# A change to a kernel

A Trainium2 kernel in raw Bass. Each change is traced through the code before it is run; then its result is given, and at the end why.

## The inputs

From the reference program:

~~~python
kernel_name = 'mk_gnn_resnorm_d1_gnn_r8_fce729'
_drawn_inputs = setup_inputs
def setup_inputs(seed: int=0):
    np.random.seed(seed)
    _w = jnp.asarray
    def _rec_inputs():
        import jax
        import jax.numpy as jnp
        _gk = jax.random.key(seed)
        x = -8.776e-05 + 1 * jax.random.normal(jax.random.fold_in(_gk, 1), (6250, 512), jnp.float32)
        _s = jax.random.randint(jax.random.fold_in(_gk, 2), (50000,), 0, 6250, jnp.int32)
        _d = jax.random.randint(jax.random.fold_in(_gk, 3), (50000,), 0, 6250, jnp.int32)
        _loop = jnp.arange(6250, dtype=jnp.int32)
        src = jnp.concatenate([_s, _d, _loop])
        dst = jnp.concatenate([_d, _s, _loop])
        _o = jnp.argsort(dst, stable=True)
        src = src[_o]
        dst = dst[_o]
        return (x, src, dst)
    x, src, dst = _rec_inputs()
    def _L0_gnn_setup():
        import jax, jax.numpy as jnp
        import numpy as np
        N_NODES = 1250
        N_EDGES = 20000
        D_IN = 512
        D_HID = 512
        D_OUT = 512
        def _gcn_norm(edge_index, n_nodes):
            loop = jnp.arange(n_nodes, dtype=edge_index.dtype)
            src = jnp.concatenate([edge_index[0], loop])
            dst = jnp.concatenate([edge_index[1], loop])
            deg = jax.ops.segment_sum(jnp.ones_like(dst, dtype=jnp.float32), dst, num_segments=n_nodes)
            dinv = jnp.where(deg > 0, jax.lax.rsqrt(jnp.maximum(deg, 1.0)), 0.0)
            norm = dinv[src] * dinv[dst]
            return (src, dst, norm)
        def _gcn_conv(x, W, b, src, dst, norm, n_nodes):
            xw = x @ W
            msg = xw[src] * norm[:, None]
            out = jax.ops.segment_sum(msg, dst, num_segments=n_nodes)
            return out + b
        key = jax.random.key(seed)
        ks = jax.random.split(key, 8)
        x = jax.random.normal(ks[0], (N_NODES, D_IN), dtype=jnp.float32)
        edge_index = jax.random.randint(ks[1], (2, N_EDGES), 0, N_NODES, dtype=jnp.int64)
        def glorot(k, fan_in, fan_out):
            s = jnp.sqrt(6.0 / (fan_in + fan_out))
            return jax.random.uniform(k, (fan_in, fan_out), dtype=jnp.float32, minval=-s, maxval=s)
        W1 = glorot(ks[2], D_IN, D_HID)
        W2 = glorot(ks[3], D_HID, D_OUT)
        W3 = glorot(ks[4], D_OUT, D_OUT)
        b1 = jnp.zeros((D_HID,), jnp.float32)
        b2 = jnp.zeros((D_OUT,), jnp.float32)
        b3 = jnp.zeros((D_OUT,), jnp.float32)
        return {'x': x, 'edge_index': edge_index, 'W1': W1, 'b1': b1, 'W2': W2, 'b2': b2, 'W3': W3, 'b3': b3}
    _L0_gnn_all = _L0_gnn_setup()
    _L0_gnn_in = {k: v for k, v in _L0_gnn_all.items() if k in ('W1', 'b1', 'W2', 'b2', 'W3', 'b3')}
    del _L0_gnn_all
    return {'x': x, 'src': src, 'dst': dst, 'L0_gnn_W1': _L0_gnn_in['W1'], 'L0_gnn_b1': _L0_gnn_in['b1'], 'L0_gnn_W2': _L0_gnn_in['W2'], 'L0_gnn_b2': _L0_gnn_in['b2'], 'L0_gnn_W3': _L0_gnn_in['W3'], 'L0_gnn_b3': _L0_gnn_in['b3']}
def setup_inputs(seed=0):
    import zlib
    import numpy as np
    out = dict(_drawn_inputs(seed))
    spreads = {'L0_gnn_b1': (0.0, 0.1), 'L0_gnn_b2': (0.0, 0.1), 'L0_gnn_b3': (0.0, 0.1)}
    factors = {}
    for name, (base, spread) in spreads.items():
        noise = np.random.default_rng([zlib.crc32(name.encode()), seed]).standard_normal(out[name].shape)
        drawn = base * np.exp(spread * noise) if base else spread * noise
        out[name] = jnp.asarray(drawn.astype(out[name].dtype))
    for name, factor in factors.items():
        out[name] = (out[name] * factor).astype(out[name].dtype)
    return out
~~~

## The kernel

This version passes the check below. Parts that the changes do not touch are left out, as marked.

~~~python
from contextlib import ExitStack
import concourse.bass as bass
from concourse import mybir
F32 = mybir.dt.float32
I32 = mybir.dt.int32
F32R = mybir.dt.float32r
BF16 = mybir.dt.bfloat16
U8 = mybir.dt.uint8
ALU = mybir.AluOpType
ACT = mybir.ActivationFunctionType
AX = mybir.AxisListType
P = 128
EPS = 1e-5
LAYERS = 3
CPQ = 4
# ... lines 16 to 18 left out
CPW = 3
CPG = CPW * CPQ
RING_QUADS = 5
# ... lines 22 to 27 stand in the diff
ASLOTS = 5
WIDE_SLOTS = 3
WINDOW = 8
# ... lines 31 to 39 left out
def gcn_three_layers_resnorm(nc, x, src, dst, W1, b1, W2, b2, W3, b3, out):
    N, D = x.shape
    E = src.shape[0]
    FB = D // P
    TILES = -(-N // P)
    LAST = N - (TILES - 1) * P
    LIST_STEPS = -(-E // (P * CPS))
    LIST_GROUPS = LIST_STEPS * CPS // LPG
    LIST_CHUNKS = LIST_STEPS * CPS
    ROW_BLOCKS = -(-LIST_CHUNKS // P)
    COLS = ROW_BLOCKS * P
# ... lines 51 to 54 left out
    X_BATCH = 4
# ... lines 56 to 58 left out
    X_BATCHES = (TILES - 1) // X_BATCH
# ... lines 60 to 65 left out
    EDGES = E - N
# ... lines 67 to 78 stand in the diff
    ALL_QUADS = len(QUAD)
    GROUP_AT = [sum(layer < l for layer, own in GROUP) for l in range(LAYERS + 1)]
    QUAD_AT = [sum(GROUP[g][0] < l for g, a in QUAD) for l in range(LAYERS + 1)]
    QUADS_TO = [sum(h <= g for h, a in QUAD) for g in range(ALL_GROUPS)]
    LAYER_QUADS = [QUAD_AT[l + 1] - QUAD_AT[l] for l in range(LAYERS)]
    DENSE_QUADS = LAYER_QUADS[1]
    BLOCKS = (TILES - 1) // BLOCK + 1
    UNITS = BLOCKS * DENSE
    WINDOWS = DENSE * P // WINDOW
    WPT = P // WINDOW
    WIN_BLOCKS = -(-WINDOWS // P)
# ... lines 90 to 97 stand in the diff
    RING = STORE_QUADS * CPQ
    LOOP_TILES = TILES - 2
# ... lines 100 to 110 left out
    UNIT_QUAD = [unit_quads(layer) for layer in range(LAYERS)]
    def load_quads(quads):
        at = [-1] * (BLOCK + 1)
# ... lines 114 to 117 left out
    LOAD_QUAD = [load_quads(quads) for quads in UNIT_QUAD]
# ... lines 119 to 124 stand in the diff
        return [k for k in range(TILES) if SPLIT_QUAD[layer][k] == q]
# ... lines 126 to 140 stand in the diff
    SHARE = -(-E // P)
# ... lines 142 to 161 left out
    assert (TILES - 1) % BLOCK == 0 and DENSE > 3 * BLOCK - 2 and YSLOTS == 2 * BLOCK and WINDOWS <= 512 and WIDTH <= 512
# ... lines 163 to 168 stand in the diff
    y_dram = [nc.dram_tensor(f"y{l}_dram", [TILES * P, D], F32, kind="Internal").ap() for l in range(LAYERS)]
    with ExitStack() as ctx:
        def sb(name, shape, dt):
            return ctx.enter_context(nc.sbuf_tensor(name, shape, dt))
        def sem(name):
            return ctx.enter_context(nc.semaphore(name))
        acc = sb("acc", [P, (TILES + 1) * D], F32)
        kept = sb("kept", [P, 2, COLS], I32)
        src_idx = kept[:, 0, :]
        lo_f = kept[:, 1, :].bitcast(F32)
        idx_stage = sb("idx_stage", [P, CPS], I32)
# ... lines 180 to 186 stand in the diff
        place_iota = sb("place_iota", [P, P], F32)
# ... lines 188 to 193 left out
        near_at = sb("near_at", [P, SHARE // NEAR], F32)
# ... lines 195 to 201 stand in the diff
        deg = sb("deg", [P, 3, TILES], F32)
        ln = sb("ln", [P, 12], F32)
# ... lines 204 to 223 stand in the diff
        x_sb = w2_sb[:, 0, :]
        turned_sb = w2_sb[:, 1, :]
# ... lines 226 to 307 left out
        y_parts = [rows.rearrange("p (c n) -> p c n", c=2)
# ... lines 309 to 314 stand in the diff
        assert len(y_rows) == len(y_parts) == YSLOTS and ASLOTS * a_words + y_words <= spare_words
        cut_extra, cut_spare = cutter(extra, extra_words), cutter(spare, spare_words)
# ... lines 317 to 319 left out
        v_hot = cut_extra(2 * 2 * WIDTH // 2).bitcast(BF16).rearrange("p (b h n) -> p b h n", b=2, h=2)
        lo_hot = cut_spare(2 * 2 * P // 2).bitcast(BF16).rearrange("p (b h n) -> p b h n", b=2, h=2)
# ... lines 322 to 330 left out
        before_win = cut_extra(P)
# ... lines 332 to 337 stand in the diff
        line_from = kept[:, :, :].rearrange("p k n -> p (k n)").bitcast(F32)
# ... lines 339 to 343 left out
        ps = ctx.enter_context(nc.psum_tensor("ps", [P, 8, 512], F32))
        ORDER_BANK, TURN_BANK, PRODUCT_BANK, DEG_BANK = 4, 4, 5, 7
        LAST_TURN_BANKS, LAST_PRODUCT_BANK = (4, 6), 2
# ... lines 347 to 354 stand in the diff
# ... lines 355 to 370 left out
        low_spread = sem("low_spread")
# ... lines 372 to 376 left out
        w_loaded = sem("w_loaded")
        x_all_loaded = sem("x_all_loaded")
        dve_done = sem("dve_done")
# ... lines 380 to 396 left out
        y0_stored = sem("y0_stored")
        groups_ready = sem("groups_ready")
# ... lines 399 to 409 left out
        added = sem("added")
        tile_staged = sem("tile_staged")
        tile_turned = sem("tile_turned")
        turn_copied = sem("turn_copied")
        tile_multiplied = sem("tile_multiplied")
        h_ready = sem("h_ready")
        y_ready = sem("y_ready")
# ... lines 417 to 429 left out
        win_values = sem("win_values")
# ... lines 431 to 434 left out
        win_kept = sem("win_kept")
        a_stored = [sem(f"a_stored{k}") for k in range(2)]
# ... lines 437 to 440 left out
# ... lines 441 to 446 stand in the diff
# ... lines 447 to 473 left out
        def units_before(layer, b):
# ... lines 475 to 480 stand in the diff
            return isinstance(v, int) and v == value
        def node_rows(dram, t, a, rows):
            return dram[bass.ds(P * t + a, rows), :]
# ... lines 484 to 487 left out
        def tile_of(t):
            return acc[:, bass.ds(D * t, D)]
        @block.sync
        def _(sp):
# ... lines 492 to 515 left out
            for t, w in ((w2_sb, W2), (w3_sb, W3)):
# ... lines 517 to 523 stand in the diff
            sp.wait_ge(tail_zeroed, 1)
            for a, rows in LAST_PARTS:
                sp.dma_start(acc[a:a + rows, (TILES - 1) * D:TILES * D], x[whole + a:whole + a + rows, :]).then_inc(x_all_loaded, 16)
# ... lines 527 to 537 left out
            def load_and_finish(t):
# ... lines 539 to 543 left out
                for a, rows in parts_of(t):
                    sp.dma_start(node_rows(out, t, a, rows), row_sb[a:a + rows, :]).then_inc(o_stored, 16)
            def tile_work(layer, t):
                if layer < LAYERS - 1:
# ... lines 548 to 553 stand in the diff
                        sp.wait_ge(win_kept, WPT * (t + 1))
                        sp.dma_start(a_dram[P * t:P * (t + 1), :], a_tiles[t % 2]).then_inc(a_stored[t % 2], 16)
# ... lines 556 to 580 left out
            def store_rows(layer, t):
# ... lines 582 to 585 left out
                else:
                    load_x(k + 1)
                    sp.wait_ge(o_ready, k + 1)
                    sp.dma_start(node_rows(out, t, 0, P), row_sb[:, :]).then_inc(o_stored, 16)
# ... lines 590 to 595 stand in the diff
                if layer == 1:
                    for k in range(2):
                        sp.wait_ge(a_stored[k], 16 * ((DENSE + 1 - k) // 2))
                    sp.wait_ge(tile_multiplied, TILES)
                for u in range(ASLOTS):
# ... lines 601 to 606 stand in the diff
# ... lines 607 to 632 left out
            with order_holds(sp):
# ... lines 634 to 640 left out
                for layer in range(LAYERS):
# ... lines 642 to 648 left out
# ... lines 649 to 654 stand in the diff
                for k in range(X_BATCHES):
# ... lines 656 to 661 left out
        def _(pool):
# ... lines 663 to 706 left out
            def gather_quad(n):
# ... lines 708 to 714 left out
                if n == 0:
                    pool.wait_ge(src_ready, 1)
                    pool.wait_ge(groups_ready, 1)
# ... lines 718 to 724 stand in the diff
# ... lines 725 to 754 left out
        def _(pe):
# ... lines 756 to 821 left out
            def weight_step(k):
# ... lines 823 to 835 left out
# ... lines 836 to 842 stand in the diff
# ... lines 843 to 847 left out
            def turn_lines():
# ... lines 849 to 858 left out
                for k in range(CPQ):
# ... lines 860 to 865 stand in the diff
# ... lines 866 to 877 left out
            def place_group(g):
# ... lines 879 to 882 left out
                if g > 0:
                    pe.wait_ge(added, 2 * g)
# ... lines 885 to 893 stand in the diff
            def turn_tile(t):
                pe.wait_ge(tile_staged, t + 1)
                if not is_static(t, 0):
                    pe.wait_ge(turn_copied, t)
# ... lines 898 to 909 stand in the diff
# ... lines 910 to 913 left out
            def turn_windows(k):
# ... lines 915 to 919 left out
# ... lines 920 to 944 stand in the diff
                bank = DENSE_BANKS[n % 2]
# ... lines 946 to 967 left out
# ... lines 968 to 986 stand in the diff
# ... lines 987 to 1036 left out
        def _(act):
# ... lines 1038 to 1064 left out
            def keep_turned(t):
                act.wait_ge(tile_turned, t + 1)
                if not is_static(t, 0):
                    act.wait_ge(tile_multiplied, t)
                act.activation(turned_sb, ps[:, TURN_BANK, :], ACT.Copy).then_inc(turn_copied, 1)
            def scale_rows(layer, t, h=h_sb, turn=None):
                act.wait_ge(h_ready, (layer * TILES + 1) + (t if turn is None else turn))
# ... lines 1072 to 1077 stand in the diff
                if not is_static(t, 0):
# ... lines 1079 to 1093 left out
            def copy_slots(g):
                rows = LAST_ROWS if own_of(g) == GROUPS - 1 else P
                act.wait_ge(summed, QUADS_TO[g])
# ... lines 1097 to 1110 stand in the diff
                    act.wait_ge(y_loaded[n % YSLOTS], 16 * loads_of(n % YSLOTS, layer, tile))
                if slot_users(layer, tile) > 0:
# ... lines 1113 to 1118 stand in the diff
                act.wait_ge(a_loaded[n % ASLOTS], 16 * (n // ASLOTS + 1))
# ... lines 1120 to 1122 left out
            def dense_layer(layer):
# ... lines 1124 to 1130 left out
                for q in range(DENSE_QUADS):
# ... lines 1132 to 1141 left out
                    for t in finished_at(layer, q):
                        if layer == LAYERS - 1:
                            std(TURN_OF[layer][t])
                        else:
                            scale_rows(layer, t, h_sb, TURN_OF[layer][t])
# ... lines 1147 to 1161 stand in the diff
                for k in range(2):
# ... lines 1163 to 1194 left out
        def _(dve):
            count = [0]
            def link(ins):
                count[0] += 1
                ins.then_inc(dve_done, 1)
                dve.wait_ge(dve_done, count[0])
            def mark(ins):
                count[0] += 1
                ins.then_inc(dve_done, 1)
            def caught_up():
                dve.wait_ge(dve_done, count[0])
# ... lines 1206 to 1280 left out
            def check_rest():
# ... lines 1282 to 1289 left out
                mark(dve.tensor_scalar(broken[:, 2:3], broken[:, 2:3], -float(P - 1), None, ALU.add))
# ... lines 1291 to 1299 stand in the diff
                caught_up()
# ... lines 1301 to 1339 left out
            def keep_lines():
# ... lines 1341 to 1348 left out
                dve.tensor_scalar(src_idx[:, 0:CHUNKS], line_vals, (1 << SRC_BITS) - 1, None, ALU.bitwise_and).then_inc(src_ready, 1)
# ... lines 1350 to 1355 stand in the diff
                firsts = ps[:, GROUP_BANK, 0:CHUNKS // CPW]
# ... lines 1357 to 1367 left out
                mark(dve.tensor_copy(slot_place[:, :], slot_i))
# ... lines 1369 to 1374 stand in the diff
                dve.wait_ge(sqrt_done, 1)
# ... lines 1376 to 1403 left out
            def add_group(g, units=0):
# ... lines 1405 to 1409 left out
                if units > 0:
                    dve.wait_ge(dense_added, units)
                own = own_of(g)
# ... lines 1413 to 1425 stand in the diff
            def norm_rows(t, last=None, turn=None):
# ... lines 1427 to 1438 left out
                dve.tensor_tensor(row, row, ps[:, X_BANK, :] if last is None else last_x[last], ALU.add).then_inc(ln_step, 1)
# ... lines 1440 to 1446 stand in the diff
                dve.tensor_scalar(ln[:, 8:9], ln[:, 7:8], EPS, None, ALU.add).then_inc(ln_step, 1)
# ... lines 1448 to 1490 left out
            def value_windows():
# ... lines 1492 to 1511 left out
                dve.tensor_tensor(v_win, v_win, keep_win, ALU.mult).then_inc(win_values, 1)
            def keep_columns(k):
# ... lines 1514 to 1520 stand in the diff
                if w >= 2:
                    dve.wait_ge(win_built, w - 1)
                for h in range(2):
                    at = h * WINDOWS + w
                    dve.tensor_scalar(lo_hot[:, w % 2, h, :], v_iota[:, HALF:HALF + P], lo_cols[:, at:at + 1], None, ALU.is_equal)
# ... lines 1526 to 1539 stand in the diff
                n = TILES * (layer - 1) + tile
# ... lines 1541 to 1546 stand in the diff
                dve.wait_ge(added, 2 * groups)
# ... lines 1548 to 1579 left out
# ... lines 1580 to 1591 stand in the diff
# ... lines 1592 to 1662 left out
def kernel(**inputs):
# ... lines 1664 to 1670 stand in the diff
        arrays[f"in_{name}_dram"] = a
        aps.append(nc.dram_tensor(f"in_{name}_dram", a.shape, mybir.dt.from_np(a.dtype), kind="ExternalInput").ap())
# ... lines 1673 to 1676 left out
~~~

## The check

Each version is built for the chip and then run in the instruction-level simulator with its race detector on. The run must end, and the outputs must be finite and agree with the reference within bounds. A version can fail by a data race, a semaphore race, a deadlock, NaN or inf, wrong values, a read of memory that it has not written, or a refusal by the build. The simulator fills memory that was never written with NaN and refuses most reads of bytes that still belong to an earlier tile.

## Change 1, to the kernel above

~~~diff
--- before.py
+++ after.py
@@ -22,6 +22,12 @@
 STORE_QUADS = 7
 DENSE = 17
 DENSE_SPARE = 700
+EARLY_DENSE = 6
+PAIR = 2
+Y0_SLOTS = 4
+A0_SLOTS = 4
+WIDE0_SLOTS = 2
+BOUNDARY = 3
 FIRST_SOURCE = 16
 BLOCK = 4
 YSLOTS = 8
@@ -67,12 +73,15 @@
     USED = -(-EDGES // P)
     GROUPS = -(-USED // CPG)
     CHUNKS = GROUPS * CPG
-    DENSE_GROUPS = (P * (EDGES // N) * DENSE - DENSE_SPARE) // (P * CPG)
+    def dense_groups(tiles):
+        return (P * (EDGES // N) * tiles - DENSE_SPARE) // (P * CPG)
+    DENSE_GROUPS, EARLY_GROUPS = dense_groups(DENSE), dense_groups(EARLY_DENSE)
     DENSE_EDGES = DENSE_GROUPS * CPG * P
     DENSE_CHUNKS = DENSE_GROUPS * CPG + DENSE
+    EARLY_CHUNKS = EARLY_GROUPS * CPG + EARLY_DENSE
     def quad_chunks(own, a):
         return [c for c in range(own * CPG + a, (own + 1) * CPG, CPW) if c < USED]
-    FIRST = [0, DENSE_GROUPS, DENSE_GROUPS]
+    FIRST = [EARLY_GROUPS, DENSE_GROUPS, DENSE_GROUPS]
     GROUP = [(layer, own) for layer in range(LAYERS) for own in range(FIRST[layer], GROUPS)]
     QUAD = [(g, a) for g, (layer, own) in enumerate(GROUP) for a in range(CPW) if quad_chunks(own, a)]
     ALL_GROUPS = len(GROUP)
@@ -90,8 +99,15 @@
     WIDTH = TILES * WINDOW
     HALF = WIDTH // 2
     TILES_UP = 1 << (TILES - 1).bit_length()
-    WIN_AT = 22
-    WIN_QUADS = LAYER_QUADS[0] - WIN_AT - 4
+    WIN_AT = 11
+    WIN_PACE = 3
+    EARLY_WINDOWS = EARLY_DENSE * WPT
+    REST_AT = WIN_AT + EARLY_WINDOWS // WIN_PACE + 1
+    REST_QUADS = LAYER_QUADS[0] - REST_AT - 6
+    PAIRS0 = (TILES + PAIR - 1) // PAIR
+    UNITS0 = PAIRS0 * EARLY_DENSE
+    UNITS0_FROM = REST_AT + 5
+    UNITS0_TO = LAYER_QUADS[0] - 6 - 3 * EARLY_DENSE
     UNITS_FROM = 2
     UNITS_TO = [0, DENSE_QUADS - 6, DENSE_QUADS - 24]
     LAST_TO = DENSE_QUADS - 3
@@ -119,6 +135,15 @@
     SPLIT_QUAD = [[-1, 0, 0, 1, 1] + [q + 2 for q in quads[BLOCK + 1:]] for quads in LOAD_QUAD]
     BLOCK_OF = [b for b in range(BLOCKS) for _ in block_of(b)]
     LAST_GROUP = [min(GROUPS - 1, (P * (EDGES // N) * (t + 1) + SPARE - 1) // (P * CPG)) for t in range(TILES)]
+    def pair_of(b):
+        return range(PAIR * b, min(PAIR * b + PAIR, TILES))
+    UNIT0_QUAD = [UNITS0_FROM + (UNITS0_TO - UNITS0_FROM) * u // UNITS0 for u in range(UNITS0)]
+    LOAD0_QUAD = [UNITS0_FROM - 4 if b < 2 else UNIT0_QUAD[(b - 1) * EARLY_DENSE - 1] + 1 for b in range(PAIRS0)]
+    SPLIT0_QUAD = [UNITS0_FROM - 2 if b < 2 else LOAD0_QUAD[b] + 1 for b in range(PAIRS0)]
+    def units0_at(q):
+        return [u for u in range(UNITS0) if UNIT0_QUAD[u] == q]
+    def splits0_at(q):
+        return [k for k in range(TILES) if SPLIT0_QUAD[k // PAIR] == q]
     def units_at(layer, q):
         return [u for u in range(UNITS) if UNIT_QUAD[layer][u] == q]
     def splits_at(layer, q):
@@ -126,15 +151,24 @@
     def first_quad(layer, own):
         return QUAD.index((GROUP.index((layer, own)), 0)) - QUAD_AT[layer]
     def finish_quads(layer):
-        dense = DENSE if layer > 0 else 0
-        sparse = [(first_quad(layer, LAST_GROUP[t] + 1) + (2 if layer == 0 else 0), 0, t) for t in range(dense, LOOP_TILES)]
-        return sorted(sparse + [(UNIT_QUAD[layer][UNITS - DENSE + t] + 1, 1, t) for t in range(dense)])
+        if layer > 0:
+            sparse = [(first_quad(layer, LAST_GROUP[t] + 1), 0, t) for t in range(DENSE, LOOP_TILES)]
+            return sorted(sparse + [(UNIT_QUAD[layer][UNITS - DENSE + t] + 1, 1, t) for t in range(DENSE)])
+        ready = sorted([(first_quad(0, LAST_GROUP[t] + 1) + 2, 0, t) for t in range(EARLY_DENSE, LOOP_TILES)]
+                       + [(UNIT0_QUAD[UNITS0 - EARLY_DENSE + t] + 3, 1, t) for t in range(EARLY_DENSE)])
+        found, at = [], -2
+        for q, late, t in ready:
+            at = max(q, at + 2)
+            found.append((at, late, t))
+        return sorted(found)
     FINISH = [finish_quads(layer) for layer in range(LAYERS)]
     TURN_OF = [{t: k for k, (q, late, t) in enumerate(finish)} for finish in FINISH]
     def finished_at(layer, q):
         return [t for at, late, t in FINISH[layer] if at == q]
     def window_quad(w):
-        return WIN_AT + WIN_QUADS * w // WINDOWS
+        if w < EARLY_WINDOWS:
+            return WIN_AT + w // WIN_PACE
+        return REST_AT + REST_QUADS * (w - EARLY_WINDOWS) // (WINDOWS - EARLY_WINDOWS)
     def windows_at(q):
         return [w for w in range(WINDOWS) if window_quad(w) == q]
     LINE_CONSTS = 6
@@ -163,6 +197,9 @@
     assert all(sorted(t for q, late, t in finish) == list(range(LOOP_TILES)) for finish in FINISH)
     assert all(LAST_GROUP[t] + 1 < GROUPS for t in range(LOOP_TILES)) and window_quad(WINDOWS - 1) < LAYER_QUADS[0] - 1
     assert all(q < LAYER_QUADS[layer] for layer in range(LAYERS) for q, late, t in FINISH[layer]) and EARLY[0] >= DENSE
+    assert all(abs(a[0] - b[0]) > 1 for a, b in zip(FINISH[0], FINISH[0][1:])) and len(pair_of(0)) == PAIR and Y0_SLOTS == 2 * PAIR
+    assert all(len(windows_at(q)) <= WIDE0_SLOTS for q in UNIT0_QUAD) and REST_AT + 2 < UNITS0_FROM and (TILES - 1) % PAIR == 0
+    assert 0 < EARLY_GROUPS and (EARLY_GROUPS + BOUNDARY) * CPG >= EARLY_DENSE * (EDGES // N + 1) + BOUNDARY * CPW
     assert FAR > 0 and (P - 2) * SHARE + SHARE + PAIR_REACH <= E and LAST_SHARE < LINE
     lines_dram = nc.dram_tensor("lines_dram", [P * LINE, 1], I32, kind="Internal").ap()
     a_dram = nc.dram_tensor("a_dram", [DENSE * P, TILES * P], U8, kind="Internal").ap()
@@ -180,7 +217,8 @@
         mask = sb("mask", [P, 2, GROUPS], F32)
         own_slot = sb("own_slot", [P, 1], F32)
         group_tile = sb("group_tile", [1, GROUPS], I32)
-        row_sb = sb("row_sb", [P, D], F32)
+        mask0 = sb("mask0", [P, 2, BOUNDARY], F32)
+        first_tiles = sb("first_tiles", [1, BOUNDARY], F32)
         h_sb = sb("h_sb", [P, D], F32)
         ident = sb("ident", [P, P], F32)
         ones = sb("ones", [P, P], F32)
@@ -195,7 +233,7 @@
         share = sb("share", [P, 4], F32)
         line_idx = sb("line_idx", [P, LINE_BLOCKS, PAIRS], I32)
         tile_first = sb("tile_first", [P, TILES], F32)
-        broken = sb("broken", [P, 12], F32)
+        broken = sb("broken", [P, 13], F32)
         unordered = sb("unordered", [1, 1], I32)
         dinv = sb("dinv", [P, TILES], F32)
         dinv_sum = sb("dinv_sum", [P, TILES], F32)
@@ -204,20 +242,24 @@
         with ExitStack() as shared:
             def first(name, shape, dt):
                 return shared.enter_context(nc.sbuf_tensor(name, shape, dt))
+            row_sb = first("row_sb", [P, D], F32)
+            y0_words = first("y0_words", [P, 4, D], F32)
             onehot = first("onehot", [P, STORE_QUADS, CPQ, P], F32)
             ring = first("ring", [P, RING, D], F32)
             w2_sb = first("w2_sb", [P, FB, D], F32)
             w123 = first("w123", [P, FB, D], F32)
             bias = first("bias", [P, LAYERS, D], F32)
         y_words = 2 * D
+        wide0 = sb("wide0", [P, WIDE0_SLOTS, PAIR * P], F32R)
+        y0_rows = sb("y0_rows", [P, 4, D], F32R)
         sb("below_dense", [P, STORE_QUADS * CPQ * P - y_words], F32)
         dense_last = sb("dense_last", [P, y_words], F32R)
         sb("ring_rows", [P, RING_QUADS * CPQ, D], F32)
         dense_first = sb("dense_first", [P, (RING - RING_QUADS * CPQ) * D], F32R)
-        sb("x_rows", [P, D], F32)
+        x_rows = sb("x_rows", [P, D], F32R)
         wide_a = sb("wide_a", [P, WIDE_SLOTS, D], F32R)
         dense_next = sb("dense_next", [P, 3 * y_words], F32R)
-        sb("above_dense", [P, D], F32)
+        above_dense = sb("above_dense", [P, D], F32R)
         assert RING - RING_QUADS * CPQ == 2 * (YSLOTS - 4) and WIDE_SLOTS == FB - 1
         wT, w23, w1_sb = (ring[:, CPS + k * FB:CPS + (k + 1) * FB, :] for k in range(3))
         w3_sb = w123
@@ -309,6 +351,11 @@
                    for rows in [dense_first[:, k * y_words:(k + 1) * y_words] for k in range(4)]
                    + [dense_next[:, k * y_words:(k + 1) * y_words] for k in range(3)] + [dense_last[:, :]]]
         a_slots = [spare[:, k * a_words:(k + 1) * a_words].bitcast(U8) for k in range(ASLOTS)]
+        y0_high = [y0_rows[:, 0, :], y0_rows[:, 2, :], x_rows[:, :], above_dense[:, :]]
+        y0_low = [y0_rows[:, 1, :], y0_rows[:, 3, :], wide_a[:, 1, :], wide_a[:, 2, :]]
+        y0_raw = [y0_words[:, 1, :], y0_words[:, 3, :], w2_sb[:, 2, :], w2_sb[:, 3, :]]
+        a0_slots = [src_idx[:, CHUNKS:CHUNKS + PAIR * P // 4].bitcast(U8)]
+        assert CHUNKS + PAIR * P // 4 <= COLS
         free_rows = y_rows[(TILES * (LAYERS - 1) - 1 - BLOCK) % YSLOTS]
         last_x = [free_rows[:, 0, :], bias[:, 2, :]]
         last_row = [row_sb, free_rows[:, 1, :]]
@@ -332,6 +379,9 @@
         win_sums = cut_spare(2 * DENSE)
         own_tile, own_node, win_first, win_limit = (cut_spare(WIN_BLOCKS) for _ in range(4))
         win_idx = cut_spare(WIN_BLOCKS).bitcast(I32)
+        a0_slots += [before_win[:, k * PAIR * P // 4:(k + 1) * PAIR * P // 4].bitcast(U8) for k in range(2)]
+        a0_slots += [cut_spare(PAIR * P // 4).bitcast(U8)]
+        assert len(a0_slots) == A0_SLOTS and len(y0_low) == Y0_SLOTS and WIDE0_SLOTS * PAIR * P == D
         spare_rows = w1_sb.rearrange("p k n -> p (k n)")
         moving, sign = (spare_rows[:, k * LINE:(k + 1) * LINE].bitcast(I32) for k in range(2))
         owner = spare_rows[:, 0:LINE_BLOCKS * P * PAIRS]
@@ -347,8 +397,9 @@
         LIST_BANK, OWNER_BANK, HIGH_BANK = 2, 7, 0
         X_BANK, BIAS_BANK, IOTA_BANK = 4, 5, 7
         GROUP_BANK, PLACE_BANK = 4, 2
-        SLOT_AT = 3 * P
-        BUILD_BANK, BUILD_BANKS, DENSE_BANKS = 6, (6, 3), (3, 6)
+        SLOT_AT, FIRST_AT = 3 * P, 3 * P
+        BUILD_BANK, DENSE_BANKS = 5, (3, 6)
+        TURN_BANKS = (BUILD_BANK, 6)
         iota_ps = ps[:, IOTA_BANK, 2 * P:3 * P]
         turned = ps[:, :, :].rearrange("p b n -> p (b n)")
         consts_ready = sem("consts_ready")
@@ -441,6 +492,17 @@
         split_ready = sem("split_ready")
         dense_done = sem("dense_done")
         dense_added = sem("dense_added")
+        b3_loaded = sem("b3_loaded")
+        first_ready = sem("first_ready")
+        first_spread = sem("first_spread")
+        mask0_ready = sem("mask0_ready")
+        a0_loaded = [sem(f"a0_loaded{k}") for k in range(A0_SLOTS)]
+        a0_ready = sem("a0_ready")
+        y0_loaded = [sem(f"y0_loaded{k}") for k in range(Y0_SLOTS)]
+        high0_ready = sem("high0_ready")
+        split0_ready = sem("split0_ready")
+        dense0_done = sem("dense0_done")
+        dense0_added = sem("dense0_added")
         any_places = sem("any_places")
         any_counted = sem("any_counted")
         any_staged = sem("any_staged")
@@ -475,6 +537,8 @@
             return (layer - 1) * UNITS + b * DENSE
         def slot_users(layer, tile):
             return units_before(layer, BLOCK_OF[tile - YSLOTS] + 1) if tile >= YSLOTS else units_before(layer, 0)
+        def units0_before(k):
+            return max(0, k // PAIR - 1) * EARLY_DENSE
         def landed(n):
             return 16 * sum(len(chunks_of(m)) for m in range(n % RING_QUADS, n + 1, RING_QUADS) if not closes_layer(m))
         def is_static(v, value):
@@ -517,7 +581,6 @@
                 sp.dma_start(t[:, :, :], w.rearrange("(k p) n -> p k n", p=P)).then_inc(w_loaded, 16)
             for l, b in enumerate((b1, b2)):
                 sp.dma_start(b_row[0:1, l, :], b.rearrange("(a d) -> a d", a=1)).then_inc(w_loaded, 16)
-            sp.dma_start(bias[:, 2, :], b3.rearrange("(a d) -> a d", a=1).broadcast_to([P, D])).then_inc(w_loaded, 16)
             whole = (TILES - 1) * P
             sp.dma_start(acc[:, 0:(TILES - 1) * D].rearrange("p (t d) -> p t d", d=D),
                          x[0:whole, :].rearrange("(t p) d -> p t d", p=P)).then_inc(x_all_loaded, 16)
@@ -548,6 +611,36 @@
                     store(layer, t)
                 else:
                     load_and_finish(t)
+            def load_b3():
+                sp.dma_start(bias[:, 2, :], b3.rearrange("(a d) -> a d", a=1).broadcast_to([P, D])).then_inc(b3_loaded, 16)
+            def load_y0(k):
+                if k == 0:
+                    sp.wait_ge(y0_stored, 16 * (X_BATCHES + 1))
+                    sp.wait_ge(win_values, 1)
+                if units0_before(k) > 0:
+                    sp.wait_ge(dense0_done, units0_before(k))
+                sp.dma_start(y0_raw[k % Y0_SLOTS], node_rows(y_dram[0], k, 0, P)).then_inc(y0_loaded[k % Y0_SLOTS], 16)
+            def load_a0(u):
+                b, t = divmod(u, EARLY_DENSE)
+                if u == 0:
+                    for k in range(2):
+                        sp.wait_ge(a_stored[k], 16 * ((EARLY_DENSE + 1 - k) // 2))
+                if u >= A0_SLOTS:
+                    sp.wait_ge(a0_ready, u - A0_SLOTS + 1)
+                width = P * len(pair_of(b))
+                sp.dma_start(a0_slots[u % A0_SLOTS][:, 0:width],
+                             a_dram[P * t:P * (t + 1), P * PAIR * b:P * PAIR * b + width]).then_inc(a0_loaded[u % A0_SLOTS], 16)
+            def load_dense0(q):
+                for b in range(PAIRS0):
+                    if LOAD0_QUAD[b] == q:
+                        for k in pair_of(b):
+                            load_y0(k)
+                if q == UNITS0_FROM - 2:
+                    for u in range(A0_SLOTS):
+                        load_a0(u)
+                for u in range(A0_SLOTS, UNITS0):
+                    if UNIT0_QUAD[u - A0_SLOTS] == q:
+                        load_a0(u)
             def store_a(q):
                 for t in range(DENSE):
                     if window_quad(WPT * t + WPT - 1) + 1 == q:
@@ -590,6 +683,7 @@
             def first_layer():
                 for q in range(LAYER_QUADS[0]):
                     store_a(q)
+                    load_dense0(q)
                     for t in finished_at(0, q):
                         store_rows(0, t)
             def start_dense(layer):
@@ -601,6 +695,8 @@
                     load_a(layer, u)
                 if layer == 1:
                     sp.wait_ge(bias_spread, 1)
+                    sp.wait_ge(dense0_done, UNITS0)
+                    load_b3()
                 sp.wait_ge(y_early, 16 * BLOCK * layer)
                 for k in range(1, BLOCK + 1):
                     load_y(layer, k)
@@ -649,6 +745,7 @@
                     if layer == 0:
                         start_dense(layer + 1)
             with sp.Else():
+                load_b3()
                 load_w1()
                 sp.wait_ge(src_padded, 1)
                 load_list(any_src, src, src_loaded)
@@ -718,7 +815,7 @@
                 if n == QUADS:
                     pool.wait_ge(w_copied, W_STEPS)
                     window_consts()
-                if n == WIN_AT - 8:
+                if n == WIN_AT - 1:
                     gather_windows()
                 if n >= RING_QUADS:
                     pool.wait_ge(summed, n - RING_QUADS + 1)
@@ -836,7 +933,7 @@
                 else:
                     i = k - 3 * FB - 4
                     product(lambda j: wT[:, j, i * P:(i + 1) * P], w23, 3 * FB + 4)
-            pe.wait_ge(w_loaded, 16 * 5)
+            pe.wait_ge(w_loaded, 16 * 4)
             for k in range(FB):
                 weight_step(k)
             with pe.Fori(0, COUNTS // 2) as m:
@@ -860,6 +957,10 @@
                     mm = pe.matmul(ps[k * WIDE:(k + 1) * WIDE, IOTA_BANK, SLOT_AT:SLOT_AT + GROUPS], ones[0:1, 0:WIDE],
                                    lo_f[0:1, k * CPW:CHUNKS:CPG], start=True, stop=True, tile_position=(0, k * WIDE))
                 mm.then_inc(slots_ready, 1)
+                pe.wait_ge(first_ready, 1)
+                pe.wait_ge(groups_ready, 1)
+                pe.matmul(ps[:, GROUP_BANK, FIRST_AT:FIRST_AT + BOUNDARY], ones[0:1, :], first_tiles[0:1, :],
+                          start=True, stop=True).then_inc(first_spread, 1)
             def sum_quad(n):
                 r, (g, a) = n % RING_QUADS, QUAD[n]
                 layer = layer_of(g)
@@ -885,9 +986,15 @@
                 pe.matmul(ps[:, PLACE_BANK, :], place_hot[0:rows, g % 2, :], slots[0:rows, g % 2, :],
                           start=True, stop=True).then_inc(placed, 1)
             def turn_done_tile(t):
-                pe.wait_ge(added, 2 * (LAST_GROUP[t] + 1))
-                if t > 0:
-                    pe.wait_ge(turn_copied, t)
+                turn = TURN_OF[0][t]
+                if t < EARLY_DENSE:
+                    pe.wait_ge(dense0_added, UNITS0 - EARLY_DENSE + t + 1)
+                    pe.wait_ge(added, 2 * BOUNDARY)
+                else:
+                    pe.wait_ge(added, 2 * (GROUP.index((0, LAST_GROUP[t])) + 1))
+                if turn > 0:
+                    pe.wait_ge(turn_copied, turn)
+                    pe.wait_ge(h_ready, turn)
                 for k in range(FB):
                     mm = pe.transpose(ps[:, TURN_BANK, k * P:(k + 1) * P], acc[:, D * t + k * P:D * t + (k + 1) * P], ident[:, :])
                 mm.then_inc(tile_turned, 1)
@@ -898,12 +1005,12 @@
                 for k in range(FB):
                     mm = pe.transpose(ps[:, TURN_BANK, k * P:(k + 1) * P], row_sb[:, k * P:(k + 1) * P], ident[:, :])
                 mm.then_inc(tile_turned, 1)
-            def multiply_tile(t):
+            def multiply_tile(t, bank=PRODUCT_BANK):
                 pe.wait_ge(turn_copied, t + 1)
                 if not is_static(t, 0):
                     pe.wait_ge(h_ready, t)
                 for k in range(FB):
-                    mm = pe.matmul(ps[:, PRODUCT_BANK, :], turned_sb[:, k * P:(k + 1) * P], w123[:, k, :],
+                    mm = pe.matmul(ps[:, bank, :], turned_sb[:, k * P:(k + 1) * P], w123[:, k, :],
                                    start=(k == 0), stop=(k == FB - 1))
                 mm.then_inc(tile_multiplied, 1)
             def sum_starts():
@@ -920,25 +1027,37 @@
                 for h in range(2):
                     for b in range(WIN_BLOCKS):
                         width = min(P, WINDOWS - P * b)
-                        mm = pe.transpose(ps[:, BUILD_BANKS[h], P * b:P * b + width],
+                        mm = pe.transpose(ps[:, TURN_BANKS[h], P * b:P * b + width],
                                           rows[0:width, b, h * P:(h + 1) * P], ident[0:width, 0:width])
                 mm.then_inc(win_turned, 1)
             def build_window(w):
                 pe.wait_ge(win_hot, w + 1)
-                if w > 1:
-                    pe.wait_ge(win_kept, w - 1)
+                if w > 0:
+                    pe.wait_ge(win_kept, w)
                 for h in range(2):
-                    mm = pe.matmul(ps[:, BUILD_BANKS[w % 2], 0:WIDTH], lo_hot[:, w % 2, h, :], v_hot[:, w % 2, h, :], start=(h == 0), stop=(h == 1))
+                    mm = pe.matmul(ps[:, BUILD_BANK, 0:WIDTH], lo_hot[:, w % 2, h, :], v_hot[:, w % 2, h, :], start=(h == 0), stop=(h == 1))
                 mm.then_inc(win_built, 1)
             def build(q):
-                if q == 7:
+                if q == 3:
                     sum_starts()
-                if q == WIN_AT - 4:
+                if q == WIN_AT - 2:
                     turn_windows(0)
-                if q == WIN_AT - 3:
+                if q == WIN_AT - 1:
                     turn_windows(1)
-                for w in windows_at(q):
-                    build_window(w)
+            def dense0_unit(u):
+                b, t = divmod(u, EARLY_DENSE)
+                bank = DENSE_BANKS[u % 2]
+                tiles = pair_of(b)
+                if t == 0:
+                    pe.wait_ge(split0_ready, tiles[-1] + 1)
+                pe.wait_ge(a0_ready, u + 1)
+                if u >= 2:
+                    pe.wait_ge(dense0_added, u - 1)
+                for k, tile in enumerate(tiles):
+                    for part in (y0_high, y0_low):
+                        mm = pe.matmul(ps[:, bank, :], wide0[:, u % WIDE0_SLOTS, P * k:P * (k + 1)], part[tile % Y0_SLOTS],
+                                       start=(k == 0 and part is y0_high), stop=(k == len(tiles) - 1 and part is y0_low))
+                mm.then_inc(dense0_done, 1)
             def dense_unit(layer, u):
                 b, t = divmod(u, DENSE)
                 n = units_before(layer, 0) + u
@@ -968,19 +1087,30 @@
             def first_layer():
                 for q in range(LAYER_QUADS[0]):
                     g, a = QUAD[q]
+                    windows, units = windows_at(q), units0_at(q)
+                    for w in windows[:1]:
+                        build_window(w)
                     sum_quad(q)
+                    for w in windows[1:2]:
+                        build_window(w)
                     if a == 0 and q > 0:
                         place_group(g - 1)
                     for t in finished_at(0, q + 1):
                         turn_done_tile(t)
                     for t in finished_at(0, q):
-                        multiply_tile(t)
+                        multiply_tile(TURN_OF[0][t], TURN_BANK)
                     build(q)
+                    for w in windows[2:]:
+                        build_window(w)
+                    for u in units:
+                        dense0_unit(u)
             def last_tiles(layer):
                 place_group(GROUP_AT[layer + 1] - 1)
                 if layer > 0:
                     return
                 pe.wait_ge(added, 2 * GROUP_AT[1])
+                pe.wait_ge(dense0_added, UNITS0)
+                pe.wait_ge(h_ready, LOOP_TILES)
                 for j in range(2):
                     rows = tile_of(LOOP_TILES + j)
                     for k in range(FB):
@@ -1072,6 +1202,8 @@
                 act.activation(tile_of(t), h[:, :], ACT.Copy, scale=dinv[:, bass.ds(t, 1)]).then_inc(y_ready, 1)
             def spread_bias(layer):
                 if layer > 0:
+                    if layer == LAYERS - 1:
+                        act.wait_ge(b3_loaded, 16)
                     act.copy(ps[:, BIAS_BANK, :], bias[:, layer, :]).then_inc(bias_spread, 1)
             def spread_x(t):
                 act.wait_ge(x_loaded, parts_done(TILES) if is_static(t, TILES - 1) else 16 * t + 16)
@@ -1097,14 +1229,14 @@
                 if g >= 2:
                     act.wait_ge(placed, g - 1)
                 act.copy(slots[0:rows, g % 2, :], ps[0:rows, g % BANKS, :]).then_inc(slots_copied, 1)
-            def keep_windows(q):
-                for w in windows_at(q):
+            def keep_windows(windows):
+                for w in windows:
                     t, k = divmod(w, WPT)
                     act.wait_ge(win_built, w + 1)
                     if k == 0 and t > 1:
                         act.wait_ge(a_stored[t % 2], 16 * (t // 2))
                     act.copy(a_tiles[t % 2].rearrange("p (s n) -> p s n", n=P)[:, :, WINDOW * k:WINDOW * (k + 1)],
-                             ps[:, BUILD_BANKS[w % 2], 0:WIDTH].rearrange("p (s n) -> p s n", n=WINDOW)).then_inc(win_kept, 1)
+                             ps[:, BUILD_BANK, 0:WIDTH].rearrange("p (s n) -> p s n", n=WINDOW)).then_inc(win_kept, 1)
             def high_part(layer, tile):
                 n = TILES * (layer - 1) + tile
                 if tile > 0:
@@ -1113,6 +1245,17 @@
                     act.wait_ge(dense_done, slot_users(layer, tile))
                 act.copy(y_parts[n % YSLOTS][:, 0, :],
                          y_rows[n % YSLOTS][:, 1, :] if tile > 0 else tile_of(source(0))).then_inc(high_ready, 1)
+            def high0(k):
+                act.wait_ge(y0_loaded[k % Y0_SLOTS], 16 * (k // Y0_SLOTS + 1))
+                if units0_before(k) > 0:
+                    act.wait_ge(dense0_done, units0_before(k))
+                act.copy(y0_high[k % Y0_SLOTS], y0_raw[k % Y0_SLOTS]).then_inc(high0_ready, 1)
+            def widen_a0(u):
+                width = P * len(pair_of(u // EARLY_DENSE))
+                act.wait_ge(a0_loaded[u % A0_SLOTS], 16 * (u // A0_SLOTS + 1))
+                if u >= WIDE0_SLOTS:
+                    act.wait_ge(dense0_done, u - WIDE0_SLOTS + 1)
+                act.copy(wide0[:, u % WIDE0_SLOTS, 0:width], a0_slots[u % A0_SLOTS][:, 0:width]).then_inc(a0_ready, 1)
             def widen_a(layer, u):
                 n = units_before(layer, 0) + u
                 width = P * len(block_of(u // DENSE))
@@ -1147,15 +1290,22 @@
             def first_layer():
                 for q in range(LAYER_QUADS[0]):
                     g = QUAD[q][0]
+                    windows = windows_at(q)
+                    for k in splits0_at(q):
+                        high0(k)
+                    keep_windows(windows[:1])
                     if q + 1 == QUADS_TO[g]:
                         copy_slots(g)
                     for t in finished_at(0, q + 1):
-                        keep_turned(t)
-                    keep_windows(q)
+                        keep_turned(TURN_OF[0][t])
+                    keep_windows(windows[1:])
+                    for u in units0_at(q + 1):
+                        widen_a0(u)
                     for t in finished_at(0, q):
-                        scale_rows(0, t)
+                        scale_rows(0, t, h_sb, TURN_OF[0][t])
             def last_tiles(layer):
                 if layer == 0:
+                    act.wait_ge(dense0_done, UNITS0)
                     for k in range(2):
                         act.wait_ge(tile_turned, LOOP_TILES + k + 1)
                         act.activation(last_turned[k], ps[:, LAST_TURN_BANKS[k], :], ACT.Copy).then_inc(turn_copied, 1)
@@ -1291,9 +1441,12 @@
                 mark(dve.tensor_scalar(broken[:, 6:7], broken[:, 10:11], -float(WIDE - 1), None, ALU.add))
                 mark(dve.tensor_scalar(broken[:, 8:9], broken[:, 8:9], -1.0, float(WINDOW), ALU.mult, ALU.add))
                 mark(dve.tensor_scalar(broken[:, 7:8], used[:, DENSE_CHUNKS - 1:DENSE_CHUNKS], -float(P * DENSE - 1), None, ALU.add))
+                mark(dve.tensor_scalar(broken[:, 12:13], used[:, EARLY_CHUNKS - 1:EARLY_CHUNKS], -float(P * EARLY_DENSE - 1), None, ALU.add))
                 mark(dve.tensor_scalar(broken[:, 3:4], broken[:, 3:4], -float(MOST_ENDS), None, ALU.add))
                 mark(dve.tensor_scalar(broken[:, 4:5], broken[:, 4:5], -float(MOST_NEAR), None, ALU.add))
-                link(dve.tensor_tensor(broken[:, 5:6], broken[:, 5:6], share[:, 0:1], ALU.mult))
+                mark(dve.tensor_tensor(broken[:, 5:6], broken[:, 5:6], share[:, 0:1], ALU.mult))
+                caught_up()
+                link(dve.tensor_tensor(broken[:, 7:8], broken[:, 7:8], broken[:, 12:13], ALU.max))
                 link(dve.tensor_reduce(broken[:, 11:12], broken[:, 0:9], AX.X, ALU.max))
                 dve.tensor_scalar(broken[:, 9:10], broken[:, 11:12], 0.0, None, ALU.is_gt).then_inc(order_checked, 1)
             def pick_moving(k):
@@ -1350,6 +1503,8 @@
                 dve.wait_ge(src_ready, 1)
                 link(dve.tensor_scalar(line_vals, line_vals, SRC_BITS, None, ALU.arith_shift_right))
                 dve.tensor_copy(lo_f[:, 0:CHUNKS], line_vals).then_inc(low_ready, 1)
+                at = HIGH_BANK * 512 + EARLY_GROUPS * CPG
+                dve.tensor_copy(first_tiles[:, :], turned[0:1, at:at + (BOUNDARY - 1) * CPG + 1:CPG]).then_inc(first_ready, 1)
                 link(dve.tensor_copy(group_tile[:, :], turned[0:1, HIGH_BANK * 512:HIGH_BANK * 512 + CHUNKS:CPG]))
             def keep_groups():
                 dve.wait_ge(low_spread, 1)
@@ -1369,6 +1524,12 @@
                 dve.tensor_scalar(mask[:, 1, :], lows, own_place[:, 0:1], 0.5, ALU.is_gt, ALU.mult).then_inc(groups_ready, 1)
                 caught_up()
                 dve.wait_ge(groups_ready, 1)
+                dve.wait_ge(first_spread, 1)
+                for part in range(2):
+                    dve.scalar_tensor_tensor(out=mask0[:, part, :], in0=ps[:, GROUP_BANK, FIRST_AT:FIRST_AT + BOUNDARY],
+                                             scalar=float(EARLY_DENSE - part), in1=mask[:, part, EARLY_GROUPS:EARLY_GROUPS + BOUNDARY],
+                                             op0=ALU.is_ge, op1=ALU.mult).then_inc(mask0_ready, 1)
+                dve.wait_ge(mask0_ready, 2)
             def invert_degrees(twice):
                 d, root, t1 = deg[:, 0, :], deg[:, 1, :], deg[:, 2, :]
                 dve.tensor_scalar(d, ps[:, DEG_BANK, 0:TILES], 1.0, None, ALU.add).then_inc(deg_ready, 1)
@@ -1413,13 +1574,15 @@
                 t = dve.value_load(group_tile[0:1, own:own + 1], min_val=0, max_val=TILES - 1)
                 for part in range(2):
                     rows = tile_of(t + part)
-                    dve.scalar_tensor_tensor(out=rows, in0=ps[:, PLACE_BANK, :], scalar=mask[:, part, own:own + 1],
+                    near = mask0[:, part, g:g + 1] if g < BOUNDARY else mask[:, part, own:own + 1]
+                    dve.scalar_tensor_tensor(out=rows, in0=ps[:, PLACE_BANK, :], scalar=near,
                                              in1=rows, op0=ALU.mult, op1=ALU.add).then_inc(added, 1)
             def bias_rows(layer, t, h=h_sb, bank=PRODUCT_BANK, turn=None):
+                k = t if turn is None else turn
                 if layer == 0:
-                    dve.wait_ge(tile_multiplied, t + 1)
-                if h is h_sb and not (layer == 0 and is_static(t, 0)):
-                    dve.wait_ge(y_ready, layer * TILES + (t if turn is None else turn))
+                    dve.wait_ge(tile_multiplied, k + 1)
+                if h is h_sb and not (layer == 0 and is_static(k, 0)):
+                    dve.wait_ge(y_ready, layer * TILES + k)
                 dve.scalar_tensor_tensor(out=h[:, :], in0=ps[:, bank, :] if layer == 0 else tile_of(t),
                                          scalar=dinv_sum[:, bass.ds(t, 1)], in1=bias[:, 0, :] if layer == 0 else ps[:, BIAS_BANK, :],
                                          op0=ALU.mult, op1=ALU.add).then_inc(h_ready, 1)
@@ -1440,7 +1603,7 @@
                 dve.wait_ge(ln_step, done + 2)
                 dve.bn_stats(ln[:, 0:6], row).then_inc(ln_step, 1)
                 stats_done = dve.to_reg(done + 3)
-                dve.wait_ge(w_loaded, 16 * 5)
+                dve.wait_ge(w_loaded, 16 * 4)
                 dve.wait_ge(ln_step, stats_done)
                 dve.bn_aggr(ln[:, 6:8], ln[:, 0:6]).then_inc(ln_step, 1)
                 dve.wait_ge(ln_step, done + 4)
@@ -1514,7 +1677,7 @@
                 dve.wait_ge(win_turned, k + 1)
                 columns = (v_cols, lo_cols)[k]
                 for h in range(2):
-                    dve.tensor_scalar(columns[:, h * WINDOWS:(h + 1) * WINDOWS], ps[:, BUILD_BANKS[h], 0:WINDOWS],
+                    dve.tensor_scalar(columns[:, h * WINDOWS:(h + 1) * WINDOWS], ps[:, TURN_BANKS[h], 0:WINDOWS],
                                       (-float(HALF + 1), 0.0)[k], None, ALU.add).then_inc(win_columns, 1)
                 dve.wait_ge(win_columns, 2 * (k + 1))
             def stage_window(w):
@@ -1526,14 +1689,14 @@
                     one = dve.tensor_scalar(v_hot[:, w % 2, h, :], v_iota, v_cols[:, at:at + 1], None, ALU.is_equal)
                 one.then_inc(win_hot, 1)
             def build(q):
-                if q == 5:
+                if q == 2:
                     window_masks()
-                if q == 8:
+                if q == 4:
                     find_windows()
-                if q == WIN_AT - 5:
+                if q == WIN_AT - 3:
                     value_windows()
-                if q in (WIN_AT - 4, WIN_AT - 3):
-                    keep_columns(q - (WIN_AT - 4))
+                if q in (WIN_AT - 2, WIN_AT - 1):
+                    keep_columns(q - (WIN_AT - 2))
                 for w in windows_at(q + 1):
                     stage_window(w)
             def low_part(layer, tile):
@@ -1541,6 +1704,19 @@
                 dve.wait_ge(high_ready, n + 1)
                 dve.tensor_tensor(y_parts[n % YSLOTS][:, 1, :], y_rows[n % YSLOTS][:, 1, :] if tile > 0 else tile_of(source(0)),
                                   y_parts[n % YSLOTS][:, 0, :].bitcast(F32), ALU.subtract).then_inc(split_ready, 1)
+            def low0(k):
+                dve.wait_ge(high0_ready, k + 1)
+                dve.tensor_tensor(y0_low[k % Y0_SLOTS], y0_raw[k % Y0_SLOTS], y0_high[k % Y0_SLOTS].bitcast(F32),
+                                  ALU.subtract).then_inc(split0_ready, 1)
+            def add0_unit(u, groups):
+                dve.wait_ge(dense0_done, u + 1)
+                if groups > 0:
+                    dve.wait_ge(added, 2 * groups)
+                if u > 0:
+                    dve.wait_ge(dense0_added, u)
+                rows = tile_of(u % EARLY_DENSE)
+                dve.scalar_tensor_tensor(out=rows, in0=ps[:, DENSE_BANKS[u % 2], :], scalar=0.5, in1=rows,
+                                         op0=ALU.mult, op1=ALU.add).then_inc(dense0_added, 1)
             def add_unit(layer, u, groups):
                 n = units_before(layer, 0) + u
                 dve.wait_ge(dense_done, n + 1)
@@ -1580,12 +1756,16 @@
             def first_layer():
                 for q in range(LAYER_QUADS[0]):
                     g, a = QUAD[q]
+                    for u in units0_at(q - 1):
+                        add0_unit(u, g - (1 if a == 0 else 0))
                     finish_quad(q)
                     if a == 0 and q > 0:
                         add_group(g - 1)
                     build(q)
                     for t in finished_at(0, q):
-                        bias_rows(0, t)
+                        bias_rows(0, t, h_sb, TURN_BANK, TURN_OF[0][t])
+                    for k in splits0_at(q):
+                        low0(k)
             def last_tiles(layer):
                 add_group(GROUP_AT[layer + 1] - 1, units_before(layer, BLOCKS) if layer > 0 else 0)
                 dve.wait_ge(added, 2 * GROUP_AT[layer + 1])
@@ -1664,7 +1844,7 @@
     import concourse.bacc as bacc
     import numpy as np
     from concourse.bass_utils import run_bass_kernel_spmd
-    nc = bacc.Bacc("TRN2", target_bir_lowering=False, num_devices=1)
+    nc = bacc.Bacc("TRN2", target_bir_lowering=False, num_devices=1, dynamic_dma_scratch_size=8192)
     arrays, aps = {}, []
     for name in _INS:
         a = np.ascontiguousarray(inputs[name])
~~~

### Trace

1. Hunks in order.
- Constants: `EARLY_DENSE = 6`, `PAIR = 2`, slot counts, `BOUNDARY = 3`.
- Counts: `FIRST[0]` becomes `EARLY_GROUPS`; new window, unit, load, split and finish schedules.
- Memory: `mask0`, `first_tiles`, one more `broken` column, `y0_words`; `row_sb` moves into the overlaid region; `wide0`, `y0_rows`, F32R `x_rows` and `above_dense`, four `a0_slots`.
- PSUM: `BUILD_BANK` 6 becomes 5, one build bank; layer-0 products move to `TURN_BANK` 4; banks 3 and 6 take layer-0 dense units.
- Semaphores: `b3_loaded`, the `first_*` pair, `mask0_ready`, and the `*0` family.
- SP, Pool, PE, ACT and DVE each gain layer-0 dense work; window preparation moves earlier; the b3 load moves; the DMA scratch becomes 8192.

2. Numbers. TILES = 49, USED = 782, GROUPS = 66. `EARLY_GROUPS` = (12288-700)//1536 = 7, `DENSE_GROUPS` = 22. Layer 0 has groups 7..65; the last holds two quads, so LAYER_QUADS[0] = 58*3+2 = 176. `EARLY_WINDOWS` = 96, `REST_AT` = 44, `REST_QUADS` = 126; window 271 falls at quad 169, below 175. `UNITS0` = 150 spans quads 49 to 151. The asserts check: 120 >= 6*17+9 = 111, and 46 < 49.

3. Finish order. The early tiles become ready at 150, 151, 152, 152, 153, 154 and are spaced by two among the sparse tiles. SPARE is left out; with a value near 700 the chain 149, 151, ... catches up at 173, below 176. `abs(a[0] - b[0]) > 1` is asserted, and the TURN_OF index replaces t in `keep_turned`, `scale_rows`, `multiply_tile` and `bias_rows`.

4. Overlay. In words: `wide0` (512) covers `row_sb`; `y0_rows` covers `y0_words`; `x_rows` covers `w2_sb[:,0]`; `wide_a[1]` and `[2]` cover `w2_sb[:,2]` and `[:,3]`; `dense_next` (3072) covers `w123` and bias 0 and 1; `above_dense` covers `bias[:,2]`. Each raw slot is exactly its low slot, so `low0` subtracts in place. Does this break `turned_sb`, live in layer 0? It is `w2_sb[:,1]`, which no y0 slot uses. Does b3 get overwritten? `load_b3` runs after `sp.wait_ge(dense0_done, UNITS0)`, and ACT waits `b3_loaded` before its layer-2 spread. The other branch loads it too. Four DMAs on `w_loaded` (W2, W3, b1, b2) match 16*4 at the printed waits.

5. Space. `y0_words` adds 4*512*4 = 8192 bytes; `mask0` 24, `first_tiles` 12, `broken` 4. The scratch gives back 8192 if the default is the 16 KiB that the Trainium skill gives for the descriptor carveout (SBUF page). The net growth is some 40 bytes before padding. The base total cannot be formed because many tensors are left out. Whether the smaller ring holds the gathers is not printed either.

6. Boundary masks. `first_tiles` reads columns 84, 96, 108 of bank 0, the first tiles of groups 7, 8, 9. `mask0` part 0 needs first >= 6, part 1 needs first >= 5, which drops exactly the contributions to tiles below 6. Does PE's write at bank 4 column 384 collide with DVE reading `firsts`? PE waits `groups_ready`, and DVE then waits `first_spread` before reading. Closed.

7. A loads. Tiles 0..5 give each `a_stored[k]` 48, and the wait is 16*((7-k)//2) = 48 for both. Could the store of tile 6 fill the count? ACT writes tile 6 only after `a_stored[0]` reaches 48, so no. Slots: unit u+4 waits `a0_ready` u+1, the widening of u. Columns `P * PAIR * b` match the (s n) layout of `a_tiles`. The last pair holds tile 48 alone, width 128.

8. y0 slots. Pair b reloads after (b-1)*6 units, which covers pair b-2, the previous owner of slots k%4. `high0` waits `y0_loaded` and `dense0_done`; `low0` waits `high0_ready`; PE waits `split0_ready`. Are rows 6250 onward of tile 48 written in `y_dram[0]`? The store line is left out; `tail_zeroed` only shows that the acc tail is zeroed. This stays an open risk.

9. Dense banks. Unit u writes bank (3,6)[u%2] after `dense0_added` u-1, meaning unit u-2 was read. `wide0` slot u%2 is rewritten after `dense0_done` u-1. The in-place add waits `dense0_added` u and the group adds: at a==0, g-1 groups have been issued, otherwise g. After three groups the sparse adds touch only tiles 6 and up.

10. Bank 4 shared by turn and product. The product comes after `turn_copied` k+1, DVE reads after `tile_multiplied` k+1, and the next transpose waits `h_ready` at turn. Does PE at quad F-1 wait for something later? The previous bias runs at quad F-2 or before by the spacing assert. Closed.

11. Bank 5 windows. PE waits `win_kept` w before window w, so one bank suffices. Three windows in quad q+1: DVE at q stages the third only after `win_built` of the first, which PE builds at the start of q+1. That needs ACT's window of quad q, kept before `scale_rows`, the ACT step that waits for DVE. Within a quad: PE first window, sum, second window, turn, third window; ACT first window, slots, turned, rest. The turn does not need the second window's keep, and the third does after it. No cycle. Bank 5 is later BIAS, which ACT itself writes in `spread_bias`, after its window copies.

12. Dense-unit cycle. ACT at q-1 widens two units of q; the second waits for the last unit of q-1, which needs units through q-2 added. DVE adds those at the start of q-1, before any wait on ACT's `scale_rows` of q-1. Units per quad are at most two, so this closes. SP's load of u+4 at UNIT(u) precedes its use by at least one quad.

13. Earlier window work. Masks at DVE quad 2, sums at PE quad 3, find at 4, Pool gather at 10, values at DVE 8. Pool reaches n = 10 after `summed` 5, met before DVE 8. `window_consts` at n == QUADS needs QUADS up to about 8 for DVE quad 2; that constant is left out.

14. End of layer 0. PE waits `dense0_added` 150 and `h_ready` 47; ACT waits `dense0_done` 150 before `last_turned`. `load_a` of layer 1 into spare is behind `tile_multiplied` 49, hence behind the last `widen_a0`. `broken[7]` joins column 12 after `caught_up`.

15. No printed line fails. The riskiest new access is `y0_high[3]` over `bias[:,2]`, closed by `sp.wait_ge(dense0_done, UNITS0)` before `load_b3`. Remaining risk lies in the tail rows, the scratch size and the unprinted constants. A pass is forecast.

Verdict before the run: it passes the check (chance of passing: 70 in 100).

### Result

The version passed the check. It also gave the right result on a Trainium2 chip.

## Why change 1 passed

A near version failed with a data race:

~~~text
PsumBankConflict: PSUM bank conflict (core 0): DVE READ(ps) and the earlier PE WRITE(ps) both use PSUM bank 4, partitions 0-31, and nothing orders them: the earlier instruction is PE instruction #958 and engine DVE is only synchronized with PE instructions through #953.
Prior Instruction I-8573 :  PE Matmult wait:S[first_ready]>=1 out=[dt.float32@ps_set+2432:[[4096, 128], [1, 3]]] in=[dt.float32@first_tiles_set:[[3, 1], [1, 3]], dt.float32@ones_set:[[128, 1], [1, 128]]] start_tensor_calc=True stop_tensor_calc=True tile_size=(32, 128) tile_position=(0, 0)  update:S[first_spread]++1
[cut]
~~~

From that version to this one:

~~~diff
--- before.py
+++ after.py
@@ -959,4 +959,5 @@
                 mm.then_inc(slots_ready, 1)
                 pe.wait_ge(first_ready, 1)
+                pe.wait_ge(groups_ready, 1)
                 pe.matmul(ps[:, GROUP_BANK, FIRST_AT:FIRST_AT + BOUNDARY], ones[0:1, :], first_tiles[0:1, :],
                           start=True, stop=True).then_inc(first_spread, 1)
~~~

The fragile place is PSUM bank 4, which is both `GROUP_BANK` and the target of the new first-tiles matmul. `firsts = ps[:, GROUP_BANK, 0:CHUNKS // CPW]` covers columns 0 to 263. The matmul writes columns 384 to 386; the message's `ps_set+2432` is 4*512 + 384. The columns are disjoint, but the rule goes by bank and partition quadrant. The Trainium skill (PSUM page) states it, and the message applies it to bank 4, partitions 0-31.

In the near version PE waited only for `first_ready`. DVE's first-tiles copy increments that, before `keep_groups`, so the matmul could run while DVE was still reading bank 4. The message names the matmul but cuts off the reader, likely a `firsts` read in `keep_groups`.

The added `pe.wait_ge(groups_ready, 1)` holds the matmul until DVE's last mask instruction, which increments `groups_ready` after the group work. DVE then does `dve.wait_ge(first_spread, 1)` before `mask0` reads the bank. Both directions are ordered. No cycle arises, because DVE raises `groups_ready` before it waits for `first_spread`.

The trace in hindsight. One detail is false: step 1 says that Pool gains layer-0 dense work, but Pool's only hunk moves `gather_windows()` from `WIN_AT - 8` to `WIN_AT - 1`; nothing in the forecast rested on it. Step 6 decided it: it asked whether the matmul at bank 4 column 384 meets DVE's `firsts` reads, and closed it with the `groups_ready` and `first_spread` waits, of which the first is the very line the near version lacks. Step 15 ranked another access, `y0_high[3]` over `bias[:,2]`, as the riskiest.

Three steps left doubts over unprinted lines: step 5 (space total and ring size), step 8 (tail rows of `y_dram[0]`) and step 13 (`QUADS`, "up to about 8", a guess). Step 3 assumed a SPARE near 700. The simulator pass settles these for the build and the checked run, and the chip run gave the right result.

To carry over. When a change adds a matmul into a PSUM bank that another engine is still reading, check for a wait on that engine's last read of the bank, even if the columns are disjoint; a semaphore raised before those reads does not order them.
